# A change to a kernel

A Trainium2 kernel in raw Bass. Each change is traced through the code before it is run; then its result is given, and at the end why.

## The inputs

From the reference program:

~~~python
kernel_name = 'mk_seq_preln_d1_jaxref_r4_e4cb5b'
~~~

The reference program's inputs, by name, type and shape:

~~~text
L0_attn_x: float32 [8, 1024, 256]
L0_attn_ln1_g: float32 [256]
L0_attn_ln1_b: float32 [256]
L0_attn_ln2_g: float32 [256]
L0_attn_ln2_b: float32 [256]
L0_attn_Wr: float32 [256, 256]
L0_attn_Ww: float32 [256, 256]
L0_attn_Wk: float32 [256, 256]
L0_attn_Wv: float32 [256, 256]
L0_attn_Wo: float32 [256, 256]
L0_attn_time_decay: float32 [256]
L0_attn_time_first: float32 [256]
L0_attn_Wkey: float32 [1024, 256]
L0_attn_Wval: float32 [256, 1024]
L0_attn_Wrec: float32 [256, 256]
L0_ffn_expert_sel: float32 [32, 256]
L0_ffn_keys: float32 [32, 256, 128]
L0_ffn_values: float32 [32, 128, 256]
~~~

## The kernel

This version passes the check below. Parts that the changes do not touch are left out, as marked.

~~~python
from contextlib import ExitStack
import numpy as np
import concourse.bass as bass
from concourse import mybir
F32 = mybir.dt.float32
F32R = mybir.dt.float32r
BF16 = mybir.dt.bfloat16
U32 = mybir.dt.uint32
I32 = mybir.dt.int32
ALU = mybir.AluOpType
ACT = mybir.ActivationFunctionType
AX_X = mybir.AxisListType.X
P = 128
LN_EPS = 1e-5
WKV_EPS = 1e-8
B, S, D, F = 8, 1024, 256, 1024
E, DE, TOPK = 32, 128, 4
N = B * S
TILE = 512
NT = N // TILE
J = TILE // P
KD = D // P
KF = F // P
assert S == 2 * TILE and D == 256
ROW = D + TOPK
BLOCK = 256
SUB = BLOCK // P
MAIN = N - TILE
LIST = MAIN + BLOCK
OVERFLOW = E * LIST
EMPTY = OVERFLOW + TOPK * TILE
LIST_ROWS = EMPTY + BLOCK
assert (TOPK + 1) * (MAIN + 1) > N * TOPK
RING = 8
UNIT = P
UNITS = -(-((N * TOPK - E) // UNIT + E) // (SUB * RING)) * SUB * RING
NSTEPS = UNITS // SUB
NBLOCKS = UNITS
OUT_ROWS = N * TOPK
W = KD * DE + D
LOADS = 8
ROUND_FIRST, SPLIT_FIRST = 3, 4
FILLS = 4
RESID_PIECES = 4
RESID_PIECE = N // P // RESID_PIECES
PART = E // LOADS
SPACED = 2 * OUT_ROWS
C_IDENT, C_TRI, C_EXPERT, C_LIST, C_OUTROW, C_BLOCK = 0, 128, 256, 288, 320, 336
C_END = C_BLOCK + UNITS
def after(eng, sem, count):
    if isinstance(count, int) and count <= 0:
        return
    eng.wait_ge(sem, count)
def program(nc, x, w_time, w_out, w_rec, w_key, w_val, ln_params, decay_in, sel_in, expert_in,
            consts_in, out, lists, expert_rows, residual):
    with ExitStack() as whole:
        def sem(name):
            return whole.enter_context(nc.semaphore(name))
        def keep(name, shape, dt=F32):
            return whole.enter_context(nc.sbuf_tensor(name, shape, dt))
        consts = keep("consts", [P, C_END])
        gates = keep("gates", [P, N // P, TOPK])
        list_end = keep("list_end", [P, E])
        count = keep("count", [P, E])
        full = keep("full", [P, E])
        zeros = keep("zeros", [P, ROW])
        ones_bf = keep("ones_bf", [P, P], BF16)
        tri_bf = keep("tri_bf", [P, P], BF16)
        ident = consts[:, C_IDENT:C_IDENT + P]
        HALF = E * W * 4
        arena_at = -(-nc.sbuf_base // 32) * 32
        keep("arena", [P, 2, E * W])
        assert nc.sbuf_base == arena_at + 2 * HALF
        experts_w = nc.alloc_sbuf_tensor_at("experts_w", [P, 2, E, W], F32R, offset=arena_at)
        experts_raw = nc.alloc_sbuf_tensor_at("experts_raw", [P, E, W], F32, offset=arena_at + HALF)
        plan_expert = keep("plan_expert", [P, UNITS], I32)
        plan_row = keep("plan_row", [P, UNITS], I32)
        plan_mark = keep("plan_mark", [P, UNITS])
        fill_row = keep("fill_row", [P, E], I32)
        plan_ready = sem("plan_ready")
        with ExitStack() as mix:
            mix_phase(nc, mix, sem, locals())
        resid = nc.alloc_sbuf_tensor_at("resid", [P, N // P, D], F32, offset=arena_at)
        assert N // P * D * 4 <= HALF
        resid_loaded = [sem(f"resid_loaded_{h}") for h in ("first", "rest")]
        with ExitStack() as experts:
            expert_phase(nc, experts, sem, locals())
        with ExitStack() as combine:
            combine_phase(nc, combine, sem, locals())
def mix_phase(nc, mix, sem, g):
    x, out = g["x"], g["out"]
    consts, gates, list_end, zeros = g["consts"], g["gates"], g["list_end"], g["zeros"]
    count, full = g["count"], g["full"]
    ones_bf, tri_bf, ident = g["ones_bf"], g["tri_bf"], g["ident"]
    residual, lists = g["residual"], g["lists"]
    experts_w, experts_raw, plan_ready = g["experts_w"], g["experts_raw"], g["plan_ready"]
    plan_expert, plan_row, plan_mark, fill_row = (g[n] for n in ("plan_expert", "plan_row", "plan_mark",
                                                                 "fill_row"))
    def sb(name, shape, dt=F32):
        return mix.enter_context(nc.sbuf_tensor(name, shape, dt))
    taken = [0, 0]
    def shared(half, name, shape, dt=F32R):
        start = taken[half]
        taken[half] += int(np.prod(shape)) * 4
        assert taken[half] <= g["HALF"]
        return nc.alloc_sbuf_tensor_at(name, [P] + shape, dt, offset=g["arena_at"] + half * g["HALF"] + start)
    def parts(half, name, shape):
        hi = shared(half, f"{name}_hi", shape)
        start = taken[half]
        lo = shared(half, f"{name}_lo", shape)
        raw = nc.alloc_sbuf_tensor_at(f"{name}_raw", [P] + shape, F32,
                                      offset=g["arena_at"] + half * g["HALF"] + start)
        return hi, lo, raw
    LO_ROW, BIAS_ROWS = 32, P
    wt_hi, wt_lo, raw_t = parts(1, "wt", [4, KD, D])
    wo_hi, wo_lo, raw_o = parts(1, "wo", [KD, D])
    wk_hi, wk_lo, raw_k = parts(0, "wk", [KD, F])
    wv_hi, wv_lo, raw_v = parts(0, "wv", [KF, D])
    wr_hi, wr_lo = (sb(f"wr_{h}", [P, KD, D], F32R) for h in ("hi", "lo"))
    raw_r = nc.alloc_sbuf_tensor_at("wr_raw", [P, KD, D], F32, offset=g["arena_at"] + g["HALF"] - KD * D * 4)
    rec_bias = sb("rec_bias", [BIAS_ROWS, D], F32R)
    ones_rows = sb("ones_rows", [BIAS_ROWS, P], F32R)
    sel = sb("sel", [P, KD, E])
    decay = sb("decay", [P, KD])
    bias_t = sb("bias_t", [P, 8])
    bias_k = sb("bias_k", [P, KF])
    minus_half = sb("minus_half", [P, J])
    two_eps = sb("two_eps", [P, 1])
    rec_bias_raw = sb("rec_bias_raw", [BIAS_ROWS, D])
    bias_columns = sb("bias_columns", [P, KD, BIAS_ROWS])
    ones_f = sb("ones_f", [P, P])
    ln = sb("ln", [P, 4, KD])
    loaded = {n: sem(f"loaded_{n}") for n in "consts t k v o r ln decay sel".split()}
    bias_done = sem("bias_done")
    folded = sem("folded")
    split_hi = sem("split_hi")
    split_lo = sem("split_lo")
    split_rest = sem("split_rest")
    setup_v = sem("setup_v")
    KRING = 4
    x_sb = sb("x_sb", [P, 2, J, D])
    xn1 = shared(1, "xn1", [2, J, D], F32)
    ratio = sb("ratio", [P, 2, J])
    xn1t_hi, xn1t_lo = (shared(1, f"xn1t_{h}", [KD, TILE]) for h in ("hi", "lo"))
    th_r = shared(1, "th_r", [KD, TILE], F32)
    u = shared(1, "u", [KD, TILE], F32)
    den = shared(1, "den", [KD, TILE], F32)
    num = shared(1, "num", [KD, TILE], F32)
    carry = sb("carry", [P, 2, KD])
    y_hi, y_lo = (shared(1, f"y_{h}", [KD, TILE]) for h in ("hi", "lo"))
    xp = sb("xp", [P, 2, J, D])
    xn2 = shared(1, "xn2", [J, D], F32)
    xn2t_hi, xn2t_lo = (sb(f"xn2t_{h}", [P, KD, TILE], F32R) for h in ("hi", "lo"))
    kr = sb("kr", [P, KRING, TILE])
    ksq = sb("ksq", [P, KRING, TILE])
    k_hi, k_lo = (shared(0, f"k_{h}", [KF, TILE]) for h in ("hi", "lo"))
    th_c = sb("th_c", [P, J, D])
    rows = sb("rows", [P, 2, J, ROW])
    x3t = sb("x3t", [P, KD, TILE])
    stats = sb("stats", [P, 3, J, 6])
    mv = sb("mv", [P, 3, J, 2])
    rs = sb("rs", [P, 3, J])
    shift_n = sb("shift_n", [P, 3, J])
    minus_mean = sb("minus_mean", [P, 3, J])
    ln_a = sb("ln_a", [P, 3, J])
    ln_b = sb("ln_b", [P, J])
    ln_c = sb("ln_c", [P, J])
    ln_d = sb("ln_d", [P, J])
    eg = sb("eg", [P, J, E])
    gate = sb("gate", [P, J, E])
    top8 = sb("top8", [P, J, 8])
    top8_at = sb("top8_at", [P, J, 8], U32)
    chosen = sb("chosen", [P, J * TOPK, E])
    mask = sb("mask", [P, J, E], BF16)
    place = sb("place", [P, J, E])
    slot_f = sb("slot_f", [P, J * TOPK])
    slot = sb("slot", [P, 2, J * TOPK], U32)
    out_row = sb("out_row", [P, J, TOPK])
    expert = sb("expert", [P, J, TOPK])
    full_before = sb("full_before", [P, E])
    shift = sb("shift", [P, E])
    over = ksq[:, 3, 0:J * E].rearrange("p (j e) -> p j e", j=J)
    blocks_i = sb("blocks_i", [P, E], I32)
    blocks = sb("blocks", [P, E])
    upto = sb("upto", [P, E])
# ... lines 186 to 191 left out
    ps = mix.enter_context(nc.psum_tensor("ps", [P, 8, 512], F32))
    TR, PR, VAL, MISC = 0, 2, 4, 6
    PLAN = PR
    def per(n):
        return [sem(s) for s in n.split()]
# ... lines 197 to 223 left out
    def settled_on(eng, s, count):
        if isinstance(count, int):
            eng.wait_ge(s, count)
        else:
            with eng.register() as value:
                eng.reg_mov(value, count)
                eng.wait_ge(setup_v, 1)
                eng.wait_ge(s, value)
    def landed(eng, sems, p, pair, back, each=1):
        after(eng, sems[(p - back) % 2], 16 * each * (pair + (p - back) // 2 + 1))
    STEPS = NT + 3
    OUTPUTS_AT, RANKS_AT, ROUTE_AT = 4, 2, 5
    def stages(t):
        if not isinstance(t, int):
            return True, True, True, True, True
        return t < NT, 1 <= t <= NT, 2 <= t <= NT + 1, t + 1 < NT, 3 <= t <= NT + 2
    def run(eng, step):
        for t in range(4):
            step(t, t % 2, t // 2)
        with eng.Fori(2, NT // 2 - 1) as pair:
            step(2 * pair, 0, pair)
            step(2 * pair + 1, 1, pair)
        for t in range(NT - 2, STEPS):
            step(t, t % 2, t // 2)
    def part(n):
        return slice(n * PART, (n + 1) * PART)
    def fill(eng, first, end):
        eng.wait_ge(plan_counts, 1)
        for e in range(first, end, FILLS):
            _, at = nc.values_load_multi_w_load_instructions(
                fill_row[0:1, e:e + FILLS], engines=(eng.engine,), min_val=0, max_val=OVERFLOW - UNIT)
            for row in at:
                eng.dma_start(lists[bass.ds(row, UNIT), :], zeros[:]).then_inc(filled, 16)
        eng.wait_ge(filled, 16 * E)
    with nc.Block() as block:
        @block.sync
        def _(sp):
            sp.dma_start(x_sb[:, 0], x[0:TILE, :].rearrange("(j p) d -> p j d", p=P)).then_inc(x_loaded[0], 16)
            for name, to, source in (("decay", decay[:], "decay_in"), ("ln", ln[:], "ln_params"),
                                     ("t", raw_t[:], "w_time"), ("consts", consts[:], "consts_in"),
                                     ("o", raw_o[:], "w_out"), ("k", raw_k[:], "w_key"),
                                     ("r", raw_r[:], "w_rec"), ("v", raw_v[:], "w_val"),
                                     ("sel", sel[:], "sel_in")):
                sp.dma_start(to, g[source]).then_inc(loaded[name], 16)
            sp.wait_ge(setup_v, 1)
            for row in range(OVERFLOW, LIST_ROWS, UNIT):
                sp.dma_start(lists[row:row + UNIT, :], zeros[:]).then_inc(area_cleared, 16)
            def step(t, p, pair):
                has_t, has_u, has_v, has_next, _ = stages(t)
                if has_next:
                    after(sp, xx_ready, t)
                    sp.dma_start(x_sb[:, 1 - p], x[bass.ds((t + 1) * TILE, TILE), :]
                                 .rearrange("(j p) d -> p j d", p=P)).then_inc(x_loaded[1 - p], 16)
                if has_v:
                    after(sp, x1_ready, t - 1)
                    sp.dma_start(residual[bass.ds((t - 2) * TILE, TILE), :]
                                 .rearrange("(j p) d -> p j d", p=P), xp[:, p]).then_inc(x1_stored[p], 16)
                if isinstance(t, int) and t == NT:
                    sp.wait_ge(o_ready, NT)
                    sp.wait_ge(xp_ready, NT)
                    sp.wait_ge(t2_ready, 2 * NT)
                    for n in range(LOADS):
                        sp.dma_start(experts_raw[:, part(n), :], g["expert_in"][:, part(n), :]
                                     ).then_inc(experts_loaded[n], 16)
            run(sp, step)
            fill(sp, 0, E // 2)
            for stored in x1_stored:
                sp.wait_ge(stored, 16 * NT // 2)
        @block.tensor
        def _(pe):
            def transposes(dst, src, k, ready):
                for j in range(J):
                    mm = pe.transpose(ps[:, dst + k, j * P:(j + 1) * P], src[:, j, k * P:(k + 1) * P], ident)
                mm.then_inc(ready, 1)
            def passes(bank, w_parts, x_parts, n_k, ready):
                (w_hi, w_lo), (x_hi, x_lo) = w_parts, x_parts
                last = 3 * n_k - 1
                n = 0
                for k in range(n_k):
                    for w, m in ((w_hi, x_hi), (w_hi, x_lo), (w_lo, x_hi)):
                        mm = pe.matmul(bank, w(k), m(k), start=n == 0, stop=n == last)
                        n += 1
                mm.then_inc(ready, 1)
            def t1(tile, q):
                after(pe, xn1_ready, tile + 1)
                after(pe, xn2t_ready, 2 * tile - 2)
                after(pe, rank_used, tile - 3)
                after(pe, eg_exp, tile - 2)
                for k in range(KD):
                    transposes(TR, xn1[:, q], k, t1_ready)
            def step(t, p, pair):
                has_t, has_u, has_v, has_next, _ = stages(t)
                U, V = t - 1, t - 2
                opening, closing = (isinstance(t, int) and t == n for n in (NT - 1, NT))
                def second_transposes():
                    if has_u:
                        after(pe, xn2_ready, U + 1)
                        after(pe, rank_used, V)
                        for k in range(KD):
                            transposes(TR, xn2, k, t2_ready)
                if isinstance(t, int) and t == 0:
                    pe.wait_ge(loaded["ln"], 16)
                    pe.wait_ge(loaded["t"], 16)
                    for m in range(8):
                        for k in range(KD):
                            mm = pe.matmul(ps[:, MISC, m:m + 1], raw_t[:, m // 2, k, (m % 2) * P:(m % 2 + 1) * P],
                                           ln[:, 1, k:k + 1], start=k == 0, stop=k == KD - 1)
                    mm.then_inc(bias_done, 1)
                    pe.wait_ge(loaded["consts"], 16)
                    t1(t, 0)
                    pe.wait_ge(split_lo, 1)
                if has_t:
                    for m in range(8):
                        if m == 0:
                            after(pe, xn1t_ready, 2 * t + 2)
                            after(pe, kr_ready, KF * (t - 1) - 1)
                        elif m == 1:
                            after(pe, kr_ready, KF * (t - 1))
                        elif m in (2, 3):
                            pe.wait_ge(u_ready, 2 * t + m - 1)
                        elif m in (4, 5):
                            pe.wait_ge(thr_ready, 2 * t + m - 3)
                        elif m == 6:
                            second_transposes()
                            after(pe, cm_ready, t - 1)
                        c = slice((m % 2) * P, (m % 2 + 1) * P)
                        passes(ps[:, (PR if m < 6 else VAL) + m % 2, :],
                               (lambda k: wt_hi[:, m // 2, k, c], lambda k: wt_lo[:, m // 2, k, c]),
                               (lambda k: xn1t_hi[:, k, :], lambda k: xn1t_lo[:, k, :]), KD, proj_ready)
                elif has_u:
                    second_transposes()
                if isinstance(t, int) and t == 0:
                    pe.wait_ge(loaded["k"], 16)
                    for m in range(KF):
                        for k in range(KD):
                            pe.matmul(ps[:, MISC + 1, D + m:D + m + 1], raw_k[:, k, m * P:(m + 1) * P],
                                      ln[:, 3, k:k + 1], start=k == 0, stop=k == KD - 1)
                    pe.wait_ge(loaded["r"], 16)
                    for k in range(KD):
                        mm = pe.matmul(ps[0:BIAS_ROWS, MISC + 1, 0:D], bias_columns[:, k, :], raw_r[:, k, :],
                                       start=k == 0, stop=k == KD - 1)
                    mm.then_inc(bias_done, 1)
                def key(m):
                    if m == 0:
                        if isinstance(t, int) and U == 0:
                            pe.wait_ge(split_rest, 1)
                        pe.wait_ge(xn2t_ready, 2 * U + 2)
                    if m < 2:
                        if has_t:
                            pe.wait_ge(ku_ready, 2 * t + m + 1)
                        elif m == 0:
                            after(pe, kr_ready, KF * U - 1)
                        else:
                            after(pe, kr_ready, KF * U)
                    else:
                        pe.wait_ge(kr_ready, KF * U + m - 1)
                    passes(ps[:, PR + m % 2, :],
                           (lambda k: wk_hi[:, k, m * P:(m + 1) * P], lambda k: wk_lo[:, k, m * P:(m + 1) * P]),
                           (lambda k: xn2t_hi[:, k, :], lambda k: xn2t_lo[:, k, :]), KD, key_ready)
                if has_u:
                    for m in range(KF // 2):
                        key(m)
                if has_v:
                    after(pe, x3_ready, V + 1)
                    if has_u:
                        pe.wait_ge(xp_ready, U + 1)
                    for k in range(KD):
                        transposes(MISC, rows[:, p, :, 0:D], k, t3_ready)
                if has_u:
                    for m in range(KF // 2, KF - 2):
                        key(m)
                if has_v:
                    pe.wait_ge(x3t_ready, 2 * V + 2)
                    if not has_u:
                        pe.wait_ge(rank_used, V)
                    elif isinstance(t, int) and V == 0:
                        pe.wait_ge(loaded["sel"], 16)
                    for j in range(J):
                        for k in range(KD):
                            mm = pe.matmul(ps[:, TR, j * E:(j + 1) * E], x3t[:, k, j * P:(j + 1) * P],
# ... lines 404 to 424 left out
                if has_next:
                    t1(t + 1, 1 - p)
                def ranks():
                    pe.wait_ge(mask_ready, V + 1)
# ... lines 429 to 442 left out
                def outputs():
                    if isinstance(t, int) and t == 0:
                        pe.wait_ge(split_lo, 2)
                    pe.wait_ge(y_ready, 2 * t + 2)
                    if has_u:
# ... lines 448 to 490 left out
        def _(act):
            def hi1(tile):
                for k in range(KD):
                    act.wait_ge(t1_ready, 2 * tile + k + 1)
                    act.activation(xn1t_hi[:, k, :], ps[:, TR + k, :], ACT.Copy).then_inc(hi1_ready, 1)
            def ln_apply(n, dst, src, tile, ready):
                act.wait_ge(rs_ready[n], tile + 1)
                for j in range(J):
                    ins = act.activation(dst[:, j, 0:D], src[:, j, :], ACT.Identity, scale=rs[:, n, j:j + 1],
                                         bias=shift_n[:, n, j:j + 1])
                ins.then_inc(ready, 1)
            def step(t, p, pair):
                has_t, has_u, has_v, has_next, _ = stages(t)
                U, V = t - 1, t - 2
                last = isinstance(t, int) and V == NT - 1
                if isinstance(t, int) and t == 0:
                    act.wait_ge(loaded["decay"], 16)
                    act.activation(decay[:], decay[:], ACT.Exp)
                    act.wait_ge(loaded["ln"], 16)
                    act.wait_ge(loaded["t"], 16)
                    for k in range(KD):
                        ins = act.activation(wt_hi[:, :, k, :], raw_t[:, :, k, :], ACT.Identity,
                                             scale=ln[:, 0, k:k + 1])
                    ins.then_inc(split_hi, 1)
                    act.wait_ge(x_loaded[0], 16)
                    ln_apply(0, xn1[:, 0], x_sb[:, 0], t, xn1_ready)
                    hi1(t)
                    act.wait_ge(loaded["o"], 16)
                    act.activation(wo_hi[:], raw_o[:], ACT.Copy).then_inc(split_hi, 1)
                    act.wait_ge(setup_v, 4)
                if has_t:
# ... lines 522 to 539 left out
                def relu(m):
                    if has_u:
                        act.wait_ge(key_ready, KF * U + m + 1)
                        if m >= KRING:
                            act.wait_ge(khi_ready, KF * U + m + 1 - KRING)
                        act.activation(kr[:, m % KRING, :], ps[:, PR + m % 2, :], ACT.Relu,
                                       bias=bias_k[:, m:m + 1]).then_inc(kr_ready, 1)
                def square(m):
                    if has_u:
                        act.wait_ge(kr_ready, KF * U + m + 1)
                        after(act, klo_ready, KF * U + m + 1 - KRING)
                        act.activation(ksq[:, m % KRING, :], kr[:, m % KRING, :], ACT.Square).then_inc(ksq_ready, 1)
                        act.activation(k_hi[:, m, :], kr[:, m % KRING, :], ACT.Square).then_inc(khi_ready, 1)
                def exponentials():
                    if has_v:
                        act.wait_ge(logits_ready, V + 1)
                        after(act, mask_ready, V)
                        act.activation(eg[:], ps[:, TR, 0:J * E].rearrange("p (j e) -> p j e", j=J), ACT.Exp,
                                       scale=-1.0).then_inc(eg_exp, 1)
                        act.wait_ge(eg_exp, V + 1)
                        act.activation(eg[:], eg[:], ACT.Identity, bias=ones_f[:, 0:1]).then_inc(eg_ready, 1)
# ... lines 561 to 593 left out
                if has_u:
# ... lines 595 to 597 left out
                    for h in range(2):
                        ins = act.activation(th_c[:, 2 * h:2 * h + 2, :],
                                             ps[:, MISC + h, :].rearrange("p (j d) -> p j d", j=2),
                                             ACT.Tanh, scale=0.5)
                    ins.then_inc(thc_ready, 1)
                if has_next:
                    hi1(t + 1)
                def y_high():
                    if has_t:
                        for m in range(KD):
                            act.wait_ge(yprod_ready, 2 * t + m + 1)
                            act.activation(y_hi[:, m, :], th_r[:, m, :], ACT.Copy).then_inc(yhi_ready, 1)
                opening = isinstance(t, int) and t == NT - 1
                square(5)
                if opening:
                    y_high()
                square(6)
                square(7)
                if not opening:
                    y_high()
                if isinstance(t, int) and t == 0:
                    for n, (hi, raw) in enumerate(((wk_hi, raw_k), (wr_hi, raw_r), (wv_hi, raw_v))):
                        act.wait_ge(folded, n + 1)
                        act.activation(hi[:], raw[:], ACT.Copy).then_inc(split_hi, 1)
                if last:
                    round_experts(SPLIT_FIRST, LOADS)
            def round_experts(first, end):
                act.wait_ge(val_ready, NT)
                for n in range(first, end):
                    act.wait_ge(experts_loaded[n], 16)
                    act.activation(experts_w[:, 0, part(n), :], experts_raw[:, part(n), :],
                                   ACT.Copy).then_inc(experts_rounded, 1)
            run(act, step)
            fill(act, E // 2, E)
        @block.vector
        def _(dve):
            def settled(s, n):
                settled_on(dve, s, n)
            def ln_stats(n, src, tile):
                after(dve, rs_ready[n], tile)
                for j in range(J):
                    ins = dve.bn_stats(stats[:, n, j, :], src[:, j, :])
                ins.then_inc(stats_ready[n], 1)
            def ln_aggr(n, tile):
                settled(stats_ready[n], tile + 1)
                for j in range(J):
                    ins = dve.bn_aggr(mv[:, n, j, :], stats[:, n, j, :])
                ins.then_inc(mv_ready[n], 1)
            def lo1(tile):
                for k in range(KD):
                    dve.wait_ge(hi1_ready, 2 * tile + k + 1)
                    dve.tensor_tensor(xn1t_lo[:, k, :], ps[:, TR + k, :], xn1t_hi[:, k, :].bitcast(F32),
                                      ALU.subtract).then_inc(xn1t_ready, 1)
            def split(hi, lo, raw, n):
                dve.wait_ge(split_hi, n + 1)
                dve.tensor_tensor(lo[:], raw[:], hi[:].bitcast(F32),
                                  ALU.subtract).then_inc(split_lo, 1)
            def split_experts(first, end):
                for n in range(first, end):
                    dve.wait_ge(experts_rounded, n + 1)
                    dve.tensor_tensor(experts_w[:, 1, part(n), :], experts_raw[:, part(n), :],
                                      experts_w[:, 0, part(n), :].bitcast(F32),
                                      ALU.subtract).then_inc(experts_split, 1)
            def first_norm_stats(tile, q):
                ln_stats(0, x_sb[:, q], tile)
                ln_aggr(0, tile)
            def step(t, p, pair):
                has_t, has_u, has_v, has_next, _ = stages(t)
                U, V = t - 1, t - 2
                opening, closing = (isinstance(t, int) and t == n for n in (NT - 1, NT))
                if isinstance(t, int) and t == 0:
                    dve.memset(minus_half[:], -0.5)
                    dve.memset(two_eps[:], 2.0 * WKV_EPS)
                    dve.memset(ones_f[:], 1.0)
                    dve.memset(zeros[:], 0.0).then_inc(setup_v, 1)
                    dve.wait_ge(x_loaded[0], 16)
                    first_norm_stats(t, 0)
                    dve.wait_ge(setup_v, 1)
                    dve.tensor_copy(ones_bf[:], ones_f[:])
                    dve.tensor_copy(ones_rows[:], ones_f[0:BIAS_ROWS, :])
                    dve.tensor_copy(bias_columns[:], zeros[:, 0:KD * BIAS_ROWS].rearrange("p (k h) -> p k h", k=KD)
                                    ).then_inc(setup_v, 1)
                    dve.wait_ge(bias_done, 1)
                    dve.wait_ge(loaded["ln"], 16)
                    dve.tensor_copy(bias_t[:], ps[:, MISC, 0:8]).then_inc(setup_v, 1)
                    dve.wait_ge(setup_v, 2)
                    for row in (0, LO_ROW):
                        dve.tensor_copy(bias_columns[:, :, row], ln[:, 3, :])
                    dve.wait_ge(setup_v, 3)
                    dve.tensor_scalar(bias_t[:, 2:4], bias_t[:, 2:4], 0.5, None, ALU.mult).then_inc(setup_v, 1)
                    dve.wait_ge(loaded["consts"], 16)
                    dve.tensor_copy(tri_bf[:], consts[:, C_TRI:C_TRI + P])
                    dve.tensor_copy(list_end[:], consts[:, C_LIST:C_LIST + E])
                    dve.tensor_copy(out_row[:], consts[:, C_OUTROW:C_OUTROW + J * TOPK]
                                    .rearrange("p (j k) -> p j k", j=J))
                    dve.wait_ge(split_hi, 1)
                    for k in range(KD):
                        ins = dve.scalar_tensor_tensor(wt_lo[:, :, k, :], raw_t[:, :, k, :], ln[:, 0, k:k + 1],
                                                       wt_hi[:, :, k, :].bitcast(F32), ALU.mult, ALU.subtract)
                    ins.then_inc(split_lo, 1)
                    lo1(t)
                    split(wo_hi, wo_lo, raw_o, 1)
                if has_u:
                    dve.wait_ge(o_ready, U + 1)
                    landed(dve, x1_stored, p, pair, 3)
                    after(dve, x3_ready, U - 1)
                    for j in range(J):
                        ins = dve.scalar_tensor_tensor(
                            xp[:, 1 - p, j, :], xn1[:, 1 - p, j, :], ratio[:, 1 - p, j:j + 1],
                            ps[:, MISC + j // 2, (j % 2) * D:(j % 2 + 1) * D], ALU.mult, ALU.add)
                    ins.then_inc(xp_ready, 1)
                    dve.wait_ge(xp_ready, U + 1)
                    ln_stats(1, xp[:, 1 - p], U)
                    ln_aggr(1, U)
                if closing:
                    route(t - 1, 1 - p, (t - 1) // 2, V - 1)
                    route_slots(t - 1, 1 - p, (t - 1) // 2, V - 1)
                if has_v:
                    dve.wait_ge(thc_ready, V + 1)
                    dve.wait_ge(val_ready, V + 1)
                    for h in range(2):
                        part = th_c[:, 2 * h:2 * h + 2, :].rearrange("p j d -> p (j d)")
                        ins = dve.scalar_tensor_tensor(part, part, 1.0, ps[:, VAL + h, :], ALU.add, ALU.mult)
                    ins.then_inc(cm_ready, 1)
                    dve.wait_ge(xx_ready, V + 1)
                    dve.wait_ge(cm_ready, V + 1)
                    dve.tensor_tensor(xp[:, p], xp[:, p], th_c[:], ALU.add).then_inc(x1_ready, 1)
                    dve.wait_ge(x1_ready, V + 1)
                    ln_stats(2, xp[:, p], V)
                    ln_aggr(2, V)
                if has_t:
                    for m in range(KD):
                        dve.wait_ge(u_ready, 2 * t + m + 1)
                        dve.wait_ge(proj_ready, 8 * t + m + 5)
                        dve.tensor_tensor(u[:, m, :], ps[:, PR + m, :], u[:, m, :],
                                          ALU.subtract).then_inc(ku_ready, 1)
                if has_u:
                    for k in range(KD):
                        dve.wait_ge(hi2_ready, 2 * U + k + 1)
                        dve.tensor_tensor(xn2t_lo[:, k, :], ps[:, TR + k, :], xn2t_hi[:, k, :].bitcast(F32),
                                          ALU.subtract).then_inc(xn2t_ready, 1)
                if has_t:
                    for m in range(KD):
                        dve.wait_ge(e_ready, 2 * t + m + 1)
                        dve.wait_ge(proj_ready, 8 * t + m + 7)
                        dve.scalar_tensor_tensor(num[:, m, :], ps[:, VAL + m, :], bias_t[:, 6 + m:7 + m],
                                                 den[:, m, :], ALU.add, ALU.mult).then_inc(ev_ready, 1)
                if isinstance(t, int) and V == NT - 1:
                    dve.wait_ge(rs_ready[2], NT)
                    split_experts(0, SPLIT_FIRST)
                def k_rest(m):
                    if has_u:
                        dve.wait_ge(ksq_ready, KF * U + m + 1)
                        dve.wait_ge(khi_ready, KF * U + m + 1)
                        dve.tensor_tensor(k_lo[:, m, :], ksq[:, m % KRING, :], k_hi[:, m, :].bitcast(F32),
                                          ALU.subtract).then_inc(klo_ready, 1)
                def scan(which, buf, m, before, ready):
                    if not has_t:
                        return
                    dve.wait_ge(before, 2 * t + m + 1)
                    if p == 1:
                        dve.wait_ge(carry_ready, t + 1)
                    dve.tensor_tensor_scan(buf[:, m, :], decay[:, m:m + 1].broadcast_to([P, TILE]),
                                           buf[:, m, :], 0.0 if p == 0 else carry[:, which, m:m + 1],
                                           ALU.mult, ALU.add).then_inc(ready, 1)
                def save_carry(which, buf, ready):
                    if has_t and p == 0:
                        dve.wait_ge(ready, 2 * t + 2)
                        dve.tensor_copy(carry[:, which, :], buf[:, :, TILE - 1]).then_inc(carry_ready, 1)
                scan(0, den, 0, ev_ready, den_ready)
                scan(0, den, 1, ev_ready, den_ready)
# ... lines 769 to 790 left out
                if has_next and not (isinstance(t, int) and t == 0):
                    lo1(t + 1)
                def y_low():
                    if has_t:
                        for m in range(KD):
                            dve.wait_ge(yhi_ready, 2 * t + m + 1)
                            dve.tensor_tensor(y_lo[:, m, :], th_r[:, m, :], y_hi[:, m, :].bitcast(F32),
                                              ALU.subtract).then_inc(y_ready, 1)
                for m in range(3 if opening else 4, KF):
                    if opening and m == 6:
# ... lines 801 to 808 left out
                if isinstance(t, int) and t == 0:
                    lo1(t + 1)
                if has_v and not opening and not closing:
                    route(t, p, pair, V)
                if not opening:
                    y_low()
                if isinstance(t, int) and t == 0:
# ... lines 816 to 819 left out
                    dve.tensor_tensor(rec_bias[lo_rows, :], rec_bias_raw[lo_rows, :],
                                      rec_bias[lo_rows, :].bitcast(F32), ALU.subtract)
                    for raw in (raw_k, raw_r):
                        for k in range(KD):
                            ins = dve.tensor_scalar(raw[:, k, :], raw[:, k, :], ln[:, 2, k:k + 1], None, ALU.mult)
                        ins.then_inc(folded, 1)
                    dve.wait_ge(loaded["v"], 16)
                    dve.tensor_scalar(raw_v[:], raw_v[:], 0.5, None, ALU.mult).then_inc(folded, 1)
                if has_v and not opening:
                    route_slots(t, p, pair, V)
            RS = 6
            def route(t, p, pair, V):
                def after_route(n):
                    dve.wait_ge(route_step, RS * V + n)
# ... lines 834 to 836 left out
                for j in range(J):
                    ins = dve.max(top8[:, j, :], gate[:, j, :])
                ins.then_inc(route_step, 1)
                settled(route_step, RS * V + 2)
                for j in range(J):
                    ins = dve.max_index(top8_at[:, j, :], top8[:, j, :], gate[:, j, :])
                ins.then_inc(route_step, 1)
                dve.tensor_copy(gates[:, bass.ds(V * J, J), :], top8[:, :, 0:TOPK])
                after_route(3)
# ... lines 846 to 853 left out
                dve.tensor_tensor(
                    chosen[:].rearrange("p (j k) e -> p j k e", j=J),
                    consts[:, C_EXPERT:C_EXPERT + E].unsqueeze(1).unsqueeze(1).broadcast_to([P, J, TOPK, E]),
                    expert[:].unsqueeze(3).broadcast_to([P, J, TOPK, E]),
                    ALU.is_equal).then_inc(route_step, 1)
# ... lines 859 to 877 left out
            def overflow():
                n = [0]
                def chained(ins):
                    n[0] += 1
                    ins.then_inc(over_step, 1)
                    dve.wait_ge(over_step, n[0])
                first = consts[:, C_LIST:C_LIST + E]
                dve.wait_ge(rank_used, NT)
                chained(dve.tensor_tensor(count[:], list_end[:], first, ALU.subtract))
                chained(dve.tensor_scalar(upto[:], count[:], float(MAIN), None, ALU.min))
                dve.tensor_tensor(fill_row[:], upto[:], first, ALU.add).then_inc(plan_counts, 1)
                chained(dve.tensor_scalar(full[:], count[:], float(MAIN), None, ALU.is_gt))
                chained(dve.tensor_tensor_scan(full_before[:], zeros[:, 0:E], full[:], 0.0, ALU.add, ALU.add))
                chained(dve.tensor_tensor(full_before[:], full_before[:], full[:], ALU.subtract))
                chained(dve.tensor_scalar(shift[:], full_before[:], float(TILE), float(OVERFLOW - MAIN),
                                          ALU.mult, ALU.add))
                chained(dve.tensor_tensor(shift[:], shift[:], first, ALU.subtract))
                dve.wait_ge(place_ready, NT)
                chained(dve.tensor_tensor(over[:], place[:], first.unsqueeze(1).broadcast_to([P, J, E]),
                                          ALU.subtract))
                chained(dve.tensor_scalar(over[:], over[:], float(MAIN), None, ALU.is_ge))
                chained(dve.tensor_tensor(over[:], over[:], shift[:].unsqueeze(1).broadcast_to([P, J, E]),
                                          ALU.mult))
                dve.tensor_tensor(place[:], place[:], over[:], ALU.add).then_inc(over_done, 1)
            def make_plan():
                n = [0]
                def chained(ins):
                    n[0] += 1
                    ins.then_inc(plan_step, 1)
                    dve.wait_ge(plan_step, n[0])
                dve.wait_ge(plan_counts, 1)
# ... lines 909 to 915 left out
                chained(dve.tensor_reduce(column[:], diag[:], AX_X, ALU.add))
                dve.tensor_scalar(passed[:], consts[0:E, C_BLOCK:C_END], column[:, 0:1], None, ALU.is_ge)
                dve.tensor_scalar(spread[:, 0, :], ones_bf[0:E, :], column[:, 1:2], None, ALU.mult)
                dve.tensor_scalar(spread[:, 1, :], ones_bf[0:E, :], column[:, 2:3], None,
                                  ALU.mult).then_inc(plan_counts, 1)
                dve.wait_ge(plan_counts, 3)
                dve.tensor_copy(pe_[:], ps[:, PLAN, 0:UNITS])
                dve.tensor_tensor(pb[:], consts[:, C_BLOCK:C_END], ps[:, PLAN + 1, 0:UNITS], ALU.subtract)
                chained(dve.tensor_copy(pf[:], ps[:, PLAN + 2, 0:UNITS]))
                chained(dve.tensor_scalar(plan_mark[:], pe_[:], 1.0, float(SPACED), ALU.add, ALU.mult))
                chained(dve.tensor_scalar(plan_expert[:], pe_[:], float(E - 1), None, ALU.min))
                chained(dve.tensor_scalar(pt[:], pe_[:], float(LIST), None, ALU.mult))
                chained(dve.scalar_tensor_tensor(pr[:], pb[:], float(UNIT), pt[:], ALU.mult, ALU.add))
                chained(dve.scalar_tensor_tensor(pt[:], pf[:], float(TILE), pt[:], ALU.mult, ALU.subtract))
                chained(dve.tensor_scalar(pt[:], pt[:], float(OVERFLOW - MAIN), None, ALU.add))
                chained(dve.scalar_tensor_tensor(pt[:], pb[:], float(MAIN // UNIT), pt[:], ALU.is_ge, ALU.mult))
# ... lines 932 to 941 left out
        def _(pool):
            def ln_scale(n, tile):
                settled_on(pool, mv_ready[n], tile + 1)
                pool.tensor_scalar(ln_a[:, n, :], mv[:, n, :, 1], LN_EPS, 1.0, ALU.add,
                                   ALU.mult).then_inc(ln_step[n], 1)
                pool.tensor_scalar(minus_mean[:, n, :], mv[:, n, :, 0], 0.0, -1.0, ALU.add, ALU.mult)
                pool.wait_ge(ln_step[n], LN * tile + 1)
                pool.tensor_tensor(rs[:, n, :], ln_a[:, n, :], minus_half[:], ALU.pow).then_inc(ln_step[n], 1)
                pool.wait_ge(ln_step[n], LN * tile + 2)
                pool.tensor_tensor(shift_n[:, n, :], minus_mean[:, n, :], rs[:, n, :],
                                   ALU.mult).then_inc(rs_ready[n], 1)
            LN = 2
            L0 = 7
            def ln0_scale(tile, q):
# ... lines 956 to 974 left out
                pool.tensor_tensor(shift_n[:, 0, :], minus_mean[:, 0, :], rs[:, 0, :],
                                   ALU.mult).then_inc(rs_ready[0], 1)
            def split(n, hi, lo, raw):
                pool.wait_ge(split_hi, n + 3)
                pool.tensor_tensor(lo[:], raw[:], hi[:].bitcast(F32), ALU.subtract).then_inc(split_rest, 1)
            def scatter(t, q, first, last):
                if not stages(t)[4]:
                    return
                if first == 0:
                    if isinstance(t, int) and t == NT + 2:
                        pool.wait_ge(area_cleared, 16 * (LIST_ROWS - OVERFLOW) // UNIT)
                    settled_on(pool, slot_ready, t - 2)
                for n in range(first, last):
                    pool.indirect_dma_start(
                        lists, bass.IndirectOffsetOnAxis(ap=slot[:, q, n:n + 1], axis=0),
                        rows[:, q, n // TOPK, :], None).then_inc(scattered[q], 16)
            def step(t, p, pair):
                has_t, has_u, has_v, has_next, _ = stages(t)
                U, V = t - 1, t - 2
# ... lines 994 to 996 left out
                def places(tile):
                    pool.wait_ge(place_ready, tile + 1)
                    if isinstance(tile, int) and tile == NT - 1:
                        pool.wait_ge(over_done, 1)
                    pool.tensor_tensor(chosen[:].rearrange("p (j k) e -> p j k e", j=J),
                                       chosen[:].rearrange("p (j k) e -> p j k e", j=J),
                                       place[:].unsqueeze(2).broadcast_to([P, J, TOPK, E]),
                                       ALU.mult).then_inc(placed_ready, 1)
# ... lines 1005 to 1038 left out
def expert_phase(nc, scope, sem, g):
# ... lines 1040 to 1043 left out
    def sb(name, shape, dt=F32):
        return scope.enter_context(nc.sbuf_tensor(name, shape, dt))
    def sems(name, n):
        return [sem(f"{name}_{i}") for i in range(n)]
    w = g["experts_w"]
    SLOTS = RING // 2
    H_LAG, Y_LAG = 2, 4
    HBANKS, YBANKS = 2, 2
    keys = sb("keys", [P, SLOTS, SUB, 2, KD * DE], F32R)
    xr = sb("xr", [P, SLOTS, SUB, ROW])
    xt_hi, xt_lo = (sb(f"xt_{h}", [P, SLOTS, KD, BLOCK], F32R) for h in ("hi", "lo"))
    h_hi, h_lo = (sb(f"h_{h}", [P, SLOTS, BLOCK], F32R) for h in ("hi", "lo"))
    mark = sb("mark", [P, SUB, TOPK])
    dest = sb("dest", [P, RING, SUB], U32)
    y = sb("y", [P, RING, SUB, D])
    ps = scope.enter_context(nc.psum_tensor("ps2", [P, 8, 512], F32))
    XT, H, Y = 0, SLOTS, SLOTS + HBANKS
# ... lines 1061 to 1065 left out
    def loop(eng, step, drain=0):
        for i in range(RING):
            step(i, i, 0)
        with eng.Fori(1, NSTEPS // RING) as ring:
            for r in range(RING):
                step(RING * ring + r, r, ring)
        for i in range(NSTEPS, NSTEPS + drain):
            step(i, i % RING, i // RING)
    def expert_of(eng, unit):
        return eng.value_load(plan_expert[0:1, bass.ds(unit, 1)], min_val=0, max_val=E - 1)
    def of_units(eng, table, step, top):
        _, values = nc.values_load_multi_w_load_instructions(
            table[0:1, bass.ds(step * SUB, SUB)], engines=(eng.engine,), min_val=0, max_val=top)
        return values
    def enters(i):
        return not isinstance(i, int) or i < NSTEPS
    def lagging(i, lag):
        return not isinstance(i, int) or lag <= i < NSTEPS + lag
    def settled_on(eng, s, n, also=None):
        if isinstance(n, int):
            eng.wait_ge(s, n)
            if also:
                eng.wait_ge(also, n)
        else:
            with eng.register() as value:
                eng.reg_mov(value, n)
                eng.wait_ge(plan_ready, 1)
                eng.wait_ge(s, value)
                if also:
                    eng.wait_ge(also, value)
    with nc.Block() as block:
        @block.sync
        def _(sp):
            def step(i, r, ring):
                at = of_units(sp, plan_row, i, LIST_ROWS - UNIT)
                after(sp, x_ready, i - SLOTS + 1)
                for s, row in enumerate(at):
                    sp.dma_start(xr[:, r % SLOTS, s, :], lists[bass.ds(row, UNIT), :]
                                 ).then_inc(rows_loaded[r % SLOTS], 16)
# ... lines 1105 to 1178 left out
        def _(dve):
            expert = {}
            def load_expert(i, r):
                expert[r] = expert_of(dve, i * SUB)
            def step(i, r, ring):
                if enters(i):
# ... lines 1185 to 1192 left out
                    dve.tensor_tensor(mark[:], xr[:, q, :, D:ROW],
                                      plan_mark[:, bass.ds(i * SUB, SUB)].unsqueeze(2).broadcast_to([P, SUB, TOPK]),
                                      ALU.subtract).then_inc(mark_ready, 1)
                    dve.wait_ge(xhi_ready, i + 1)
                    dve.tensor_tensor(xt_lo[:, q].rearrange("p k b -> p (k b)"), ps[:, XT + q, :],
                                      xt_hi[:, q].rearrange("p k b -> p (k b)").bitcast(F32),
                                      ALU.subtract).then_inc(x_ready, 1)
                    if r < RING - 1:
                        load_expert(i + 1, r + 1)
                if lagging(i, H_LAG):
                    b, q = i - H_LAG, (r - H_LAG) % SLOTS
                    dve.wait_ge(hhi_ready, b + 1)
                    dve.scalar_tensor_tensor(h_lo[:, q, :], ps[:, H + q % HBANKS, 0:BLOCK], 0.0,
                                             h_hi[:, q, :].bitcast(F32), ALU.max, ALU.subtract
                                             ).then_inc(h_ready, 1)
                if enters(i):
# ... lines 1209 to 1214 left out
        def _(pool):
            def step(i, r, ring):
                settled_on(pool, ycopy_ready, i + 1, dest_ready)
                for s in range(SUB):
                    pool.indirect_dma_start(
                        expert_rows, bass.IndirectOffsetOnAxis(ap=dest[:, r, s:s + 1], axis=0), y[:, r, s, :],
                        None, bounds_check=OUT_ROWS - 1, oob_is_err=False).then_inc(sent[r], 16)
            loop(pool, step)
            for r in range(RING):
                pool.wait_ge(sent[r], 16 * SUB * NSTEPS // RING)
def combine_phase(nc, scope, sem, g):
    gates, expert_rows, resid, out = g["gates"], g["expert_rows"], g["resid"], g["out"]
    resid_loaded = g["resid_loaded"]
    GROUPS = 2
    STEPS = N // P // GROUPS
    DEPTH = 8
    ye = scope.enter_context(nc.sbuf_tensor("ye", [P, DEPTH, GROUPS, TOPK, D], F32))
# ... lines 1232 to 1234 left out
    ADDS = TOPK * GROUPS
    assert DEPTH * GROUPS == RESID_PIECE
    with nc.Block() as block:
        def loop(eng, step):
            for i in range(DEPTH):
                step(i, i, 0)
            with eng.Fori(1, STEPS // DEPTH) as ring:
                for r in range(DEPTH):
                    step(DEPTH * ring + r, r, ring)
        @block.sync
        def _(sp):
            def step(i, r, ring):
                tokens = GROUPS * P
                after(sp, sum_step, ADDS * (i - DEPTH + 1))
                sp.dma_start(ye[:, r], expert_rows[bass.ds(i * (tokens * TOPK), tokens * TOPK), :]
                             .rearrange("(g p k) d -> p g k d", p=P, k=TOPK)).then_inc(ye_loaded[r], 16)
            loop(sp, step)
# ... lines 1252 to 1269 left out
        def _(act):
            def step(i, r, ring):
                act.wait_ge(sum_step, ADDS * (i + 1))
                act.dma_start(out[bass.ds(i * (GROUPS * P), GROUPS * P), :].rearrange("(g p) d -> p g d", p=P),
                              resid[:, bass.ds(i * GROUPS, GROUPS), :]).then_inc(stored, 16)
            loop(act, step)
            act.wait_ge(stored, 16 * STEPS)
def kernel(**inputs):
# ... lines 1278 to 1280 left out
    def rows_first(w, k):
        return w.T.reshape(k, P, -1).transpose(1, 0, 2)
    consts = np.zeros((P, C_END), np.float32)
    p = np.arange(P)
    consts[:, C_IDENT:C_IDENT + P] = np.eye(P)
    consts[:, C_TRI:C_TRI + P] = p[:, None] < p[None, :]
    consts[:, C_EXPERT:C_EXPERT + E] = np.arange(E)
    consts[:, C_LIST:C_LIST + E] = np.arange(E) * LIST
    consts[:, C_OUTROW:C_OUTROW + J * TOPK] = ((np.arange(J)[None, :, None] * P + p[:, None, None]) * TOPK
                                              + np.arange(TOPK) + SPACED).reshape(P, -1)
    consts[:, C_BLOCK:C_END] = np.arange(NBLOCKS)
    laid = {
        "x": a["x"].reshape(N, D),
# ... lines 1294 to 1301 left out
        "expert_in": np.concatenate([a["keys"].reshape(E, KD, P, DE).transpose(2, 0, 1, 3).reshape(P, E, KD * DE),
                                     a["values"].transpose(1, 0, 2)], axis=2),
        "consts_in": consts,
    }
    nc = bacc.Bacc("TRN2", target_bir_lowering=False, num_devices=1)
    arrays, args = {}, {}
    for name, v in laid.items():
        arrays[f"in_{name}"] = np.ascontiguousarray(v)
        args[name] = nc.dram_tensor(f"in_{name}", v.shape, mybir.dt.from_np(v.dtype), kind="ExternalInput").ap()
    args["out"] = nc.dram_tensor("out_dram", (N, D), F32, kind="ExternalOutput").ap()
    args["lists"] = nc.dram_tensor("lists", (LIST_ROWS, ROW), F32, kind="Internal").ap()
    args["expert_rows"] = nc.dram_tensor("expert_rows", (N * TOPK, D), F32, kind="Internal").ap()
    args["residual"] = nc.dram_tensor("residual", (N, D), F32, kind="Internal").ap()
# ... lines 1315 to 1318 left out
~~~

## The check

Each version is built for the chip and then run in the instruction-level simulator with its race detector on. The run must end, and the outputs must be finite and agree with the reference within bounds. A version can fail by a data race, a semaphore race, a deadlock, NaN or inf, wrong values, a read of memory that it has not written, or a refusal by the build. The simulator fills memory that was never written with NaN and refuses most reads of bytes that still belong to an earlier tile.

## Change 1, to the kernel above

~~~diff
--- before.py
+++ after.py
@@ -325,12 +325,13 @@
                     pe.wait_ge(loaded["ln"], 16)
                     pe.wait_ge(loaded["t"], 16)
                     for m in range(8):
+                        if m == 5:
+                            pe.wait_ge(loaded["consts"], 16)
+                            t1(t, 0)
                         for k in range(KD):
                             mm = pe.matmul(ps[:, MISC, m:m + 1], raw_t[:, m // 2, k, (m % 2) * P:(m % 2 + 1) * P],
                                            ln[:, 1, k:k + 1], start=k == 0, stop=k == KD - 1)
                     mm.then_inc(bias_done, 1)
-                    pe.wait_ge(loaded["consts"], 16)
-                    t1(t, 0)
                     pe.wait_ge(split_lo, 1)
                 if has_t:
                     for m in range(8):
@@ -677,8 +678,15 @@
                     dve.tensor_copy(ones_rows[:], ones_f[0:BIAS_ROWS, :])
                     dve.tensor_copy(bias_columns[:], zeros[:, 0:KD * BIAS_ROWS].rearrange("p (k h) -> p k h", k=KD)
                                     ).then_inc(setup_v, 1)
+                    dve.wait_ge(loaded["ln"], 16)
+                    dve.wait_ge(loaded["t"], 16)
+                    dve.wait_ge(split_hi, 1)
+                    for k in range(KD):
+                        ins = dve.scalar_tensor_tensor(wt_lo[:, :, k, :], raw_t[:, :, k, :], ln[:, 0, k:k + 1],
+                                                       wt_hi[:, :, k, :].bitcast(F32), ALU.mult, ALU.subtract)
+                    ins.then_inc(split_lo, 1)
+                    lo1(t)
                     dve.wait_ge(bias_done, 1)
-                    dve.wait_ge(loaded["ln"], 16)
                     dve.tensor_copy(bias_t[:], ps[:, MISC, 0:8]).then_inc(setup_v, 1)
                     dve.wait_ge(setup_v, 2)
                     for row in (0, LO_ROW):
@@ -690,12 +698,6 @@
                     dve.tensor_copy(list_end[:], consts[:, C_LIST:C_LIST + E])
                     dve.tensor_copy(out_row[:], consts[:, C_OUTROW:C_OUTROW + J * TOPK]
                                     .rearrange("p (j k) -> p j k", j=J))
-                    dve.wait_ge(split_hi, 1)
-                    for k in range(KD):
-                        ins = dve.scalar_tensor_tensor(wt_lo[:, :, k, :], raw_t[:, :, k, :], ln[:, 0, k:k + 1],
-                                                       wt_hi[:, :, k, :].bitcast(F32), ALU.mult, ALU.subtract)
-                    ins.then_inc(split_lo, 1)
-                    lo1(t)
                     split(wo_hi, wo_lo, raw_o, 1)
                 if has_u:
                     dve.wait_ge(o_ready, U + 1)
~~~

### Trace

1. The diff, in order.
 - PE, step t=0: `pe.wait_ge(loaded["consts"], 16)` and `t1(t, 0)` move from after the bias loop to its m=5 trip. Banks: MISC (6) for the loop, TR and TR+1 (0, 1) for the transposes. Semaphores: xn1_ready, t1_ready, bias_done.
 - DVE, t=0: waits on loaded ln, loaded t and split_hi, then the `wt_lo` subtraction and `lo1(t)`, now stand before `dve.wait_ge(bias_done, 1)`. Buffers: raw_t, wt_hi, wt_lo, ln, xn1t_lo. Semaphores: split_lo, hi1_ready, xn1t_ready.
 - DVE: the old `wt_lo` and `lo1` block after the consts copies goes away.

2. PE in MISC. Trips m=0..4 write `ps[:, MISC, m:m + 1]` with start at k=0 and stop at k=1. Does the interruption break a sum? Each m group ends before the next begins, and the transposes write banks 0 and 1. The Trainium skill's PSUM page says first_mm clears bits over one bank and the written quadrants, not data, so finished column 4 stays intact and column 5 starts its own group. This holds.

3. PE waits. `t1(0, 0)` needs xn1_ready >= 1; its other counts, -2, -3 and -2, are skipped by `after`. xn1_ready comes from ACT `ln_apply`, behind rs_ready[0] from Pool, behind mv_ready[0] from DVE `first_norm_stats`, which still precedes the moved block. Could a cycle form? ACT up to `hi1(0)` waits on decay, ln, t, x_loaded, rs_ready and t1_ready. None needs bias_done. ln0_scale and Pool's opening lines are partly left out, so any setup_v wait there cannot be seen; no printed line closes a cycle.

4. DVE lo1(0) waits hi1_ready 1, then 2. ACT reads bank 0, then bank 1, while DVE follows one bank behind after each increment. PE by then writes bank 6. There is no bank conflict there. `bias_t` is still copied from MISC after bias_done, which is incremented on the m=7, k=1 matmul.

5. Counts. setup_v still goes 1, 2, 3, 4 in DVE order; split_lo still goes 1 for wt and 2 for wo. ACT gives split_hi 1 on wt_hi before it goes on. These counts do not change meaning.

6. Bytes of the moved write. `wt_hi, wt_lo, raw_t = parts(1, "wt", [4, KD, D])`. In `parts`, `start = taken[half]` is taken after hi is placed; lo is then placed at start, and raw uses `offset=... + start` too. The shape is 4*2*256*4 = 8192 bytes. HALF is 32*512*4 = 65536. Thus wt_hi occupies arena_at + 65536 up to +73728, and both wt_lo and raw_t occupy +73728 up to +81920. The DVE instruction writes over raw_t in place.

7. Who else reads raw_t? ACT reads it for wt_hi, and split_hi >= 1 orders that before the DVE write. PE reads `raw_t[:, m // 2, k, ...]` as the stationary operand in all 16 bias matmuls. What orders those before the write?
 - The removed order was `dve.wait_ge(bias_done, 1)`, earlier in the DVE stream than the `wt_lo` write. It now comes after the write.
 - split_hi comes from ACT, whose waits before it are decay, ln and t only; nothing from PE reaches it.
 - loaded ln and t come from DMAs that PE does not signal.
 - setup_v is DVE's own. mv_ready and rs_ready carry nothing from PE.
 - hi1_ready does descend from t1_ready, but `lo1` waits on it only after the write has been issued, and even then it covers only m=0..4.

8. The trips concretely. For m=0..4, PE can be reading raw_t while DVE rewrites it with residues. For m=5..7, PE first waits for consts and xn1_ready, so its reads of `raw_t[:, 2, k, P:2P]` and `raw_t[:, 3, ...]` come later still. DVE has no need to hold for them: k=0 rewrites all four planes at k=0, k=1 the rest. No semaphore path runs in the other direction either: PE's wait on split_lo comes after the loop. The accesses are unordered both ways. A bias column built from residues would also make bias_t wrong.

9. Weighing. The MISC/TR interleaving, counts and visible waits hold. The in-place write of wt_lo over raw_t, unordered with PE's reads of the same 8192 bytes, exists on every schedule, and the race detector would meet it in the opening step, before any output is compared. Wrong values would come second. The forecast is a data race between the DVE write and PE's bias matmuls.

Verdict before the run: it fails with a data race (chance of passing: 3 in 100).

### Result

The version read memory that it had not written, or went out of bounds.

~~~text
RuntimeError: Attempt to read data for sbuf tensor wt_raw_53 (id: 23) accessed memory that's potentially conflicting with
  - wt_lo_52 (line 106, 
~~~

## Why change 1 failed

Another version passed the same check. Against the failing version:

~~~diff
--- before.py
+++ after.py
@@ -112,7 +112,9 @@
                                       offset=g["arena_at"] + half * g["HALF"] + start)
         return hi, lo, raw
     LO_ROW, BIAS_ROWS = 32, P
-    wt_hi, wt_lo, raw_t = parts(1, "wt", [4, KD, D])
+    wt_hi, wt_lo = (shared(1, f"wt_{h}", [4, KD, D]) for h in ("hi", "lo"))
+    raw_t = nc.alloc_sbuf_tensor_at("wt_raw", [P, 4, KD, D], F32,
+                                    offset=g["arena_at"] + g["HALF"] - 5 * KD * D * 4)
     wo_hi, wo_lo, raw_o = parts(1, "wo", [KD, D])
     wk_hi, wk_lo, raw_k = parts(0, "wk", [KD, F])
     wv_hi, wv_lo, raw_v = parts(0, "wv", [KF, D])
~~~

`parts` gives lo and raw one offset: `start = taken[half]` is read before lo is placed and used again for raw. For wt that is 4*2*256*4 = 8192 shared bytes of `wt_lo` and `raw_t`. The passing kernel had `dve.wait_ge(bias_done, 1)` before the `wt_lo` write, so all 16 bias matmuls had read `raw_t`. In the change the waits that DVE adds before the `wt_lo` write are the ln and t loads and `split_hi` 1, and none of its waits before that write, `x_loaded[0]` and its own counts included, depends on the bias matmuls.

PE meanwhile stops at m=5 for consts and `xn1_ready`. ACT raises `split_hi` before its `ln_apply`, so DVE is released earlier than PE. Likely m=5 then reads `wt_raw` bytes that `wt_lo` has taken over; the message names both tensors, but its printed part does not name the reader. The rule is the check's and the message's: most reads of bytes now held by another tensor are refused.

The repair puts `raw_t` at `arena_at + HALF - 10240`, which is 55296 to 63488 from `arena_at`, ending where `wr_raw` starts. `wt_lo` no longer destroys it, so this is a cure. `k_lo` reuses the region only from step t=1.

By the code a chip is exposed too: nothing keeps the residues out of the later bias matmuls, giving a wrong `bias_t`. Not run on a chip.

The trace in hindsight. Steps 6 to 8 reached the real pair, and their counts hold: 8192 bytes, and `bias_done` the lost order. Step 9 went wrong: "the race detector would meet it in the opening step". It assumed that an unordered write and read on shared bytes is reported as a race, without asking what the checker does with two tensor names on one address.

Step 8 held the answer. It noted that m=5..7 first wait for `xn1_ready`, yet did not connect that to ACT's order, `ins.then_inc(split_hi, 1)` before `ln_apply(0, xn1[:, 0], ...)`. Followed through, the DVE write most likely lands before the m=5 read of `raw_t`, and the stated refusal of bytes held by another tile then applies.

The second fault named, wrong values, is a consequence of the same overlap. The passing version lacks it, since `raw_t` has its own bytes there while the biases are computed.

To carry over. When a write is moved ahead of a wait, check whether its destination aliases a buffer that another engine still reads under another name. If that reader is held back until after the write, the ownership refusal may come before a race report, as it did here.
